# A change to a kernel

A Trainium2 kernel in raw Bass. Each change is traced through the code before it is run; then its result is given, and at the end why.

## The inputs

The reference program's inputs, by name, type and shape:

~~~text
x: float32 [6250, 256]
src: int32 [106250]
dst: int32 [106250]
L0_gnn_W1: float32 [256, 256]
L0_gnn_b1: float32 [256]
L0_gnn_W2: float32 [256, 256]
L0_gnn_b2: float32 [256]
L0_mix_W_qkv: float32 [256, 384]
L0_mix_W_out: float32 [128, 256]
L0_mix_b_out: float32 [256]
L0_ffn_W1: float32 [256, 1024]
L0_ffn_b1: float32 [1024]
L0_ffn_Wg: float32 [1024, 8]
L0_ffn_bg: float32 [8]
L0_ffn_Wd: float32 [8, 1024, 256]
L0_ffn_bd: float32 [8, 256]
L1_gnn_W_self: float32 [256, 256]
L1_gnn_W_neigh: float32 [256, 256]
L1_gnn_b: float32 [256]
L1_mix_w_qkv: float32 [256, 768]
L1_mix_b_qkv: float32 [768]
L1_mix_norm_g: float32 [256]
L1_mix_norm_b: float32 [256]
L1_mix_w_fc1: float32 [256, 768]
L1_mix_b_fc1: float32 [768]
L1_mix_w_fc2: float32 [768, 256]
L1_mix_b_fc2: float32 [256]
L1_ffn_sW1: float32 [256, 256]
L1_ffn_sb1: float32 [256]
L1_ffn_sW2: float32 [256, 128]
L1_ffn_sb2: float32 [128]
L1_ffn_sW3: float32 [128, 256]
L1_ffn_sb3: float32 [256]
L1_ffn_eW1: float32 [4, 256, 128]
L1_ffn_eb1: float32 [4, 128]
L1_ffn_eW2: float32 [4, 128, 64]
L1_ffn_eb2: float32 [4, 64]
L1_ffn_eW3: float32 [4, 64, 256]
L1_ffn_eb3: float32 [4, 256]
L1_ffn_gW: float32 [256, 4]
L1_ffn_gb: float32 [4]
~~~

## The kernel

This version passes the check below. Parts that the changes do not touch are left out, as marked.

~~~python
from contextlib import ExitStack
import concourse.bass as bass
from concourse import mybir
F32 = mybir.dt.float32
BF16 = mybir.dt.bfloat16
I32 = mybir.dt.int32
ALU = mybir.AluOpType
ACT = mybir.ActivationFunctionType
AX = mybir.AxisListType
P = 128
N = 6250
D = 256
E = 106250
T = -(-N // P)
LAST = N - (T - 1) * P
CH = -(-E // P)
CHR = 896
KC = CHR // P
PAD_DST = 8191
RING = 16
VIS = -(-(CH + T - 1) // RING) * RING
VC = CHR // P
HID = 1024
NE = 8
HC = HID // P
REG = (T + 1) * P
JUNK = NE * REG
ZERO = JUNK + P
# ... lines 29 to 32 left out
    def __init__(self, eng, sem, per=0):
        self.eng, self.sem, self.per, self.base, self.k = eng, sem, per, 0, 0
    def tile(self, t):
        assert self.k in (0, self.per)
        self.base, self.k = t * self.per, 0
# ... lines 38 to 42 left out
class Step:
    def __init__(self, sem, depth=2):
        self.sem, self.depth = sem, depth
    def after(self, t):
        return self.sem, t + 1 + self.depth
    def room(self, t):
        return self.sem, t + 1
def tiles(eng, *parts, n=T, unroll=2):
# ... lines 51 to 63 left out
def build(nc, A, out):
    with ExitStack() as ctx:
# ... lines 66 to 68 left out
        def sem(name, keep=False):
            s = nc.alloc_semaphore(name=name)
            if not keep:
                stage_sems.append(s)
            return s
# ... lines 74 to 79 left out
        XN = sb("XN", [P, T * D])
        AR = sb("AR", [P, T * D + T * (D + 1)])
        ACC = AR[:, 0:T * D]
        KV = AR[:, T * D:T * (2 * D + 1)].rearrange("p (t c) -> p t c", c=D + 1)
        KVf = AR[:, T * D:T * (2 * D + 1)]
        R = AR[:, T * D:2 * T * D]
        rows = sb("rows", [P, RING * D])
        wreg = sb("wreg", [P, 3600])
        work = sb("work", [P, 2048])
        mring = sb("mring", [P, 4 * P])
        idx_stage = sb("idx_stage", [P, RING], I32)
        src_idx = sb("src_idx", [P, CHR], I32)
        dst_rel = sb("dst_rel", [P, CHR])
        acc_at = sb("acc_at", [1, CHR], I32)
        slot = sb("slot", [1, T], I32)
        ident = sb("ident", [P, P])
        iota = sb("iota", [P, P])
        one = sb("one", [P, 1])
# ... lines 98 to 102 left out
        dinv = sb("dinv", [P, T])
# ... lines 104 to 106 left out
        gates = sb("gates", [P, 2 * T * NE])
        gate = gates[:, 0:T * NE]
        gtmp = gates[:, T * NE:2 * T * NE]
        gsml = sb("gsml", [P, 2 * T])
        ps = [ctx.enter_context(nc.psum_tensor(f"ps{b}", [P, 512], F32)) for b in range(8)]
        table = [dram(f"table{n}", [T * P, D]) for n in range(3)]
        src_pad, dst_pad = dram("src_pad", [CHR, P], I32), dram("dst_pad", [CHR, P], I32)
        at_dram = dram("at_dram", [CHR], I32)
        h_sorted = dram("h_sorted", [ZERO + P, HID])
        y_sorted = dram("y_sorted", [BLK * P, D])
        pos_f = deg
# ... lines 118 to 129 stand in the diff
            return nc.values_load_multi_w_load_instructions(
                ap, engines=(engine,), min_val=0, max_val=most,
                skip_runtime_bounds_check_because="VectorE clamped these offsets to 0..(T-1)*D before they were stored")[1]
# ... lines 133 to 160 left out
        ones = KVf[:, 7000:7000 + P]
# ... lines 162 to 165 left out
        tot, end, first0, last, cnt0, key, _, _ = (work[:, 1024 + 64 * n:1024 + 64 * n + T] for n in range(8))
# ... lines 167 to 169 left out
        with nc.Block() as block:
            s_x, s_e, s_sp, s_cst, s_iota = (sem(n) for n in ("x_in", "e_in", "e_pad", "consts", "iotas"))
            s_ef, s_et, s_hr, s_lo, s_hd, s_ha, s_hi, s_hm = (sem(n) for n in "ef et high_ready one_lo hi_diff hi_abs one_hi hm".split())
            s_ds, s_tot, s_cv, s_vr, s_vf, s_vt = (sem(n) for n in ("ds", "tot", "cv", "vr", "vf", "vt"))
            s_key, s_srt = sem("sort_key"), sem("sorted")
            s_at, s_ad, s_v0, s_lnf, s_xn, s_ve, s_sl = (sem(n) for n in ("at", "ad", "v0", "lnf", "xn0", "ve", "sl"))
# ... lines 176 to 200 left out
            def _(g):
# ... lines 202 to 224 left out
                for k in range(VC):
                    for a, pad in enumerate((src_pad, dst_pad)):
                        g.indirect_dma_start(out=e_i[:, a, k, :], out_offset=None, in_=pad,
                                             in_offset=bass.IndirectOffsetOnAxis(ap=newton[:, k:k + 1].bitcast(I32), axis=0)
# ... lines 229 to 379 left out
        def col(t):
            return bass.ds(t * D, D)
        xrow = [work[:, b * D:(b + 1) * D] for b in range(2)]
        xT = [work[:, (2 + b) * D:(3 + b) * D] for b in range(2)]
        small = work[:, 1024:2048]
        bias_ps = ps[7]
        def load_bias(sp, dst, src, s):
            sp.dma_start(dst, src.partition_broadcast(P)).then_inc(s, 16)
        def start(eng, *steps):
            for step in steps:
                eng.sem_inc(step.sem, step.depth)
        def steps(prefix, names):
            return [Step(sem(prefix + n)) for n in names.split()]
        def to_table(sp, n, h, s_tab):
            with sp.Fori(0, T) as i:
                sp.wait_ge(*h.after(i))
                sp.dma_start(table[n][bass.ds(i * P, P), :], ACC[:, bass.ds(i * D, D)]).then_inc(s_tab, 16)
            sp.wait_ge(s_tab, T * 16)
        w1kv = wreg[:, 0:1024].rearrange("p (c n) -> p c n", c=2)
        kmax = small[:, 0:P]
        with nc.Block() as block:
# ... lines 401 to 403 left out
            def _(sp):
                sp.dma_start(w1kv[:, :, 0:D], A["L0_gnn_W1"].rearrange("(c p) n -> p c n", p=P)).then_inc(s_w, 16)
                sp.dma_start(w1kv[:, :, D:2 * D], A["L0_mix_W_qkv"][:, P:3 * P].rearrange("(c p) n -> p c n", p=P)).then_inc(s_w, 16)
                to_table(sp, 0, h, s_tab)
            @block.gpsimd
            def _(g):
                g.memset(KV[:, :, D:D + 1], 1.0).then_inc(s_one, 1)
            @block.scalar
            def _(a):
                start(a, row, xt)
                def a_row(t, b):
                    a.wait_ge(*tp.room(t))
                    a.copy(xrow[b], XN[:, col(t)]).then_inc(row.sem, 1)
                def a_xt(t, b):
                    a.wait_ge(*tp.after(t))
                    a.wait_ge(*mm.room(t))
                    a.copy(xT[b], ps[b][:, 0:D]).then_inc(xt.sem, 1)
                tiles(a, (a_row, 0), (a_xt, 0))
            @block.tensor
            def _(pe):
                start(pe, tp, mm)
                pe.wait_ge(s_w, 32)
                def p_tp(t, b):
                    pe.wait_ge(*row.after(t))
                    pe.wait_ge(*xt.room(t))
                    pe.transpose(ps[b][:, 0:P], xrow[b][:, 0:P], ident[:, :])
                    pe.transpose(ps[b][:, P:D], xrow[b][:, P:D], ident[:, :]).then_inc(tp.sem, 1)
                def p_mm(t, b):
                    pe.wait_ge(*xt.after(t))
                    for s in (kv, h, mx):
                        pe.wait_ge(*s.room(t))
                    pe.matmul(ps[2 + b][:, :], xT[b][:, 0:P], w1kv[:, 0, :], start=True, stop=False)
                    pe.matmul(ps[2 + b][:, :], xT[b][:, P:D], w1kv[:, 1, :], start=False, stop=True).then_inc(mm.sem, 1)
                tiles(pe, (p_tp, 0), (p_mm, 1))
            @block.vector
            def _(v):
# ... lines 440 to 442 left out
                def v_h(t, b):
                    v.wait_ge(*mm.after(t))
                    v.tensor_scalar(ACC[:, col(t)], ps[2 + b][:, 0:D], dinv[:, bass.ds(t, 1)], None, ALU.mult).then_inc(h.sem, 1)
# ... lines 446 to 456 left out
        g0 = wreg[:, 1024:1536].rearrange("p (c n) -> p c n", c=2)
        w2 = wreg[:, 1536:2048].rearrange("p (c n) -> p c n", c=2)
        wqT, m1 = wreg[:, 2048:2304], wreg[:, 2304:2560]
        cbd, cT = small[:, 4 * P:5 * P], small[:, 5 * P:6 * P]
        with nc.Block() as block:
            sub, ex, cx = steps("c_", "sub ex cx")
            s_w, s_v, s_p, s_a = sem("c_w"), sem("c_v"), sem("c_p"), sem("c_a")
            @block.sync
            def _(sp):
                sp.dma_start(wq, A["L0_mix_W_qkv"][:, 0:P].rearrange("(c p) n -> p c n", p=P)).then_inc(s_w, 16)
                sp.dma_start(wout, A["L0_mix_W_out"]).then_inc(s_w, 16)
                sp.dma_start(w2, A["L0_gnn_W2"].rearrange("(c p) n -> p c n", p=P)).then_inc(s_w, 16)
                sp.wait_ge(s_w, 48)
            @block.scalar
            def _(a):
                start(a, ex)
                def a_ex(t, b):
                    a.wait_ge(*sub.after(t))
                    a.wait_ge(*cx.room(t))
                    a.activation(erow[b], KV[:, bass.ds(t, 1), 0:P].rearrange("p t c -> p (t c)"), ACT.Exp).then_inc(ex.sem, 1)
                tiles(a, (a_ex, 0))
# ... lines 478 to 501 left out
            def _(v):
# ... lines 503 to 511 left out
                tiles(v, (v_sub, 0))
# ... lines 513 to 520 left out
                v.wait_ge(s_p, 5)
                link(v.tensor_copy(cT, ps[4][:, 0:P]))
                v.wait_ge(s_p, 6)
# ... lines 524 to 704 stand in the diff
        bgr, i8 = wreg[:, 3136:3144], wreg[:, 3144:3152]
        ltri = wreg[:, 3152:3152 + P]
        ones = wreg[:, 3280:3280 + P]
# ... lines 708 to 711 left out
        WD = AR[:, WD0:WD0 + NE * HC * D]
        bdtab = AR[:, WD0 + NE * HC * D:WD0 + NE * HC * D + NE * D]
        hr = [AR[:, WD0 + NE * HC * D + b * HID:WD0 + NE * HC * D + (b + 1) * HID] for b in range(3)]
# ... lines 715 to 720 stand in the diff
        s_wd = sem("s_wd")
        gate3 = gate.rearrange("p (t e) -> p t e", e=NE)
# ... lines 723 to 743 stand in the diff
            if k == 0:
                return v.bn_stats(st, x)
            if k == 1:
# ... lines 747 to 763 left out
        s_gr = [sem(f"f_g{u}") for u in range(RING // 2)]
        s_mv, s_av, s_abs, s_hot = (sem("f_" + n) for n in "visit added abs hot".split())
        srow, ftp, fxt, ffm, fhb, fgl, ft8, fht, flg, fsl, fpf, fps = (
            Step(sem("f_" + n), 1) for n in "srow tp xt mm hb gl t8 ht lg sl pf pos".split())
        s_w, s_k, s_kc, s_ns, s_sl, s_ps = (sem("f_" + n) for n in "w k kc norm route place".split())
        s_sc = [sem(f"f_sc{b}") for b in range(3)]
        NS = NORM + 3
        with nc.Block() as block:
            @block.sync
            def _(sp):
                load_bias(sp, b_row, A["L0_gnn_b2"], s_w)
                sp.dma_start(ff1, A["L0_ffn_W1"].rearrange("(c p) n -> p c n", p=P)).then_inc(s_w, 16)
                sp.dma_start(wg, A["L0_ffn_Wg"].rearrange("(k p) n -> p k n", p=P)).then_inc(s_w, 16)
                load_bias(sp, b1row, A["L0_ffn_b1"], s_w)
                load_bias(sp, bgr, A["L0_ffn_bg"], s_w)
                sp.wait_ge(s_w, 5 * 16)
# ... lines 780 to 783 left out
            def _(g):
                g.memset(ltri, 1.0).then_inc(s_k, 1)
                g.memset(ones, 1.0).then_inc(s_k, 1)
                g.memset(valid, 1.0).then_inc(s_k, 1)
                g.memset(junk_row, 0.0).then_inc(s_k, 1)
                g.iota(idx_stage[:, 4:5], pattern=[[0, 1]], base=0, channel_multiplier=1).then_inc(s_k, 1)
                g.iota(idx_stage[:, 8:16], pattern=[[REG, NE]], base=0, channel_multiplier=0).then_inc(s_k, 1)
                g.wait_ge(s_k, 6)
                g.affine_select(out=ltri, in_=ltri, compare_op=ALU.is_gt, fill=0.0, base=0, pattern=[[1, P]],
                                channel_multiplier=-1).then_inc(s_k, 1)
                g.affine_select(out=valid[:, T - 1:T], in_=valid[:, T - 1:T], compare_op=ALU.is_gt, fill=0.0, base=LAST,
                                pattern=[[0, 1]], channel_multiplier=-1).then_inc(s_k, 1)
                def visit(x):
                    u = x % RING
                    if x >= RING and x % 2 == 0:
                        g.wait_ge(s_mv, x + 2 - RING)
                    g.indirect_dma_start(out=rows[:, u * D:(u + 1) * D], out_offset=None, in_=table[1],
# ... lines 801 to 807 stand in the diff
                                             in_=hr[f % 3], in_offset=None).then_inc(s_sc[f % 3], 16)
                turns(0, T + 4, side, visit)
                for b in range(3):
                    g.wait_ge(s_sc[b], 16 * ((T - 1 - b) // 3 + 1))
            @block.scalar
            def _(a):
                start(a, fgl, fht)
                def one_hot(Q):
                    if Q >= 3:
                        a.wait_ge(s_mv, 4 * Q - 8)
                    for k in range(4):
                        a.activation(hot[Q % 3][:, k * P:(k + 1) * P], iota[:, :], ACT.Abs, scale=-1.0,
                                     bias=dst_rel[:, 4 * Q + k:4 * Q + k + 1]).then_inc(s_abs, 1)
                    a.wait_ge(s_abs, 4 * Q + 4)
                    a.activation(hot[Q % 3], hot[Q % 3], ACT.Relu, scale=-1.0, bias=one[:, :]).then_inc(s_hot, 1)
                def visit(x):
                    if x % 4 == 3 and x // 4 + 2 < VIS // 4:
# ... lines 825 to 838 stand in the diff
            @block.tensor
            def _(pe):
                start(pe, ftp, ffm, ft8, flg, fpf)
                pe.wait_ge(s_k, 8)
                def visit(x):
                    Q = x // 4
# ... lines 845 to 894 stand in the diff
                start(v, srow, fxt, fhb, fsl, fps)
                link = Chain(v, s_kc)
                held = {}
# ... lines 898 to 900 left out
                link(v.tensor_scalar(i8, iota[:, 0:NE], -1.0, float(NE), ALU.mult, ALU.add))
# ... lines 902 to 904 left out
                def visit(x):
                    if x % RING == 0:
                        held["cols"] = loads(mybir.EngineType.DVE, acc_at[0:1, x:x + RING], (T - 1) * D)
                    if x % 2 == 1:
                        v.wait_ge(s_mv, x + 1)
                        for y in (x - 1, x):
# ... lines 911 to 917 stand in the diff
                    if k > 0 or s > 0:
                        v.wait_ge(s_ns, NS * s + k)
                    if k == 0:
                        t = tile_of(s)
                        held["x"] = XN[:, bass.ds(t * D, D)]
                        v.wait_ge(s_w, 5 * 16)
                        v.wait_ge(s_av, bound(s + 1) if s < T - 1 else VIS)
                        v.scalar_tensor_tensor(zbuf, ACC[:, bass.ds(t * D, D)], dinv[:, bass.ds(t, 1)], b_row, ALU.mult,
                                               ALU.add).then_inc(s_ns, 1)
                    elif k == 1:
                        v.scalar_tensor_tensor(held["x"], zbuf, 0.0, held["x"], ALU.max, ALU.add).then_inc(s_ns, 1)
                    elif k < NORM + 2:
                        norm(v, k - 2, held["x"], n_stats, n_w).then_inc(s_ns, 1)
                    else:
                        v.wait_ge(*ftp.room(s))
                        v.tensor_scalar(f_row, held["x"], n_w[:, 0:1], n_w[:, 3:4], ALU.subtract, ALU.mult).then_inc(s_ns, 1)
                        v.wait_ge(s_ns, NS * s + NS)
                        v.sem_inc(srow.sem, 1)
                def route(f, k):
                    v.wait_ge(s_sl, 6 * f + k)
                    if k == 0:
                        v.wait_ge(*flg.after(f))
                        v.wait_ge(*fpf.room(f))
                        v.tensor_tensor(l8, ps[7][:, 0:NE], bgr, ALU.add).then_inc(s_sl, 1)
                    if k == 1:
                        v.tensor_copy(gate[:, bass.ds(tile_of(f) * NE, NE)], l8)
# ... lines 944 to 948 left out
                    if k == 4:
                        if f < T - 1:
                            v.tensor_scalar(sel8, key8, km, None, ALU.is_equal).then_inc(s_sl, 1)
                        else:
                            v.tensor_scalar(sel8, key8, km, valid[:, T - 1:T], ALU.is_equal, ALU.mult).then_inc(s_sl, 1)
                    if k == 5:
                        v.tensor_copy(gtmp[:, bass.ds(tile_of(f) * NE, NE)], sel8).then_inc(s_sl, 1)
                        v.wait_ge(s_sl, 6 * f + 6)
                        v.sem_inc(fsl.sem, 1)
                def place(f, k):
                    v.wait_ge(s_ps, 5 * f + k)
                    if k == 0:
                        v.wait_ge(*fpf.after(f))
                        v.tensor_tensor(rnk8, ps[7][:, NE:2 * NE], cnt, ALU.add).then_inc(s_ps, 1)
                    if k == 1:
                        v.scalar_tensor_tensor(key8, rnk8, 1.0, sel8, ALU.mult, ALU.mult, accum_out=posv).then_inc(s_ps, 1)
# ... lines 965 to 971 left out
                    if k == 4:
                        v.tensor_copy(pos_f[:, bass.ds(tile_of(f), 1)], idx_stage[:, f % 3:f % 3 + 1]).then_inc(s_ps, 1)
                        v.wait_ge(s_ps, 5 * f + 5)
                        v.sem_inc(fps.sem, 1)
                def side(i, q):
# ... lines 977 to 1001 stand in the diff
        NG = 4
        zrow = rows[:, 0:HID]
        tail_i = idx_stage[:, 0:NE]
        ecol = small[:, 600:664]
        bt = [ecol[:, 8 * q:8 * q + 8] for q in range(4)]
        bcol = [ecol[:, 32 + q:33 + q] for q in range(8)]
        btab = [rows[0:1, 3 * HID + q * P:3 * HID + q * P + P].bitcast(I32) for q in range(3)]
        with nc.Block() as block:
            s_v, s_a, s_ti, s_z, s_zt, s_bt, s_bp = (sem("g_" + n) for n in "v a ti z zt bt bp".split())
            mxg, sm = gsml[:, 0:T], gsml[:, T:2 * T]
            @block.sync
            def _(sp):
# ... lines 1014 to 1016 left out
                load_bias(sp, bdtab, A["L0_ffn_bd"].rearrange("e n -> (e n)"), s_wd)
                sp.wait_ge(s_z, 1)
# ... lines 1019 to 1021 left out
            def _(g):
                g.memset(zrow, 0.0).then_inc(s_z, 1)
                g.wait_ge(s_z, 1)
                g.wait_ge(s_ti, 1)
                for e in range(NE):
                    g.indirect_dma_start(out=h_sorted, out_offset=bass.IndirectOffsetOnAxis(ap=tail_i[:, e:e + 1], axis=0),
# ... lines 1028 to 1030 left out
            def _(a):
                a.wait_ge(s_a, 1)
                a.activation(gate, gate, ACT.Exp).then_inc(s_a, 1)
            @block.tensor
            def _(pe):
                pe.wait_ge(s_bp, 1)
                for q in range(3):
                    pe.transpose(ps[0][0:1, q * P:(q + 1) * P], bcol[4 + q], ident[:, :]).then_inc(s_bp, 1)
# ... lines 1039 to 1088 left out
        with nc.Block() as block:
# ... lines 1090 to 1094 left out
            def _(sp):
                def s_h(t, b):
                    at = sp.value_load(hoff[0:1, bass.ds(t, 1)], min_val=0, max_val=ZERO)
# ... lines 1098 to 1106 left out
            def _(a):
                start(a, c2)
                def a_c(t, b):
                    a.wait_ge(*t8.after(t))
                    a.wait_ge(*ex.room(t))
                    a.copy(bT[b][:, 512:1024], ps[2 * b + 1][:, :]).then_inc(c2.sem, 1)
                tiles(a, (a_c, 0), n=BLK)
# ... lines 1114 to 1149 left out
        U = AR[:, T * D:]
# ... lines 1151 to 1160 left out
        hot = [U[:, 3840 + 512 * q:3840 + 512 * (q + 1)] for q in range(4)]
# ... lines 1162 to 1165 left out
        f_row, f_xT = U[:, 9728:9984], U[:, 9984:10240]
# ... lines 1167 to 1255 left out
                def p_tp(t, b):
                    pe.wait_ge(*row.after(t))
                    pe.wait_ge(*xt.room(t))
                    pe.transpose(ps[b % 2][:, 0:P], x3[b][:, 0:P], ident[:, :])
                    pe.transpose(ps[b % 2][:, P:D], x3[b][:, P:D], ident[:, :]).then_inc(tp.sem, 1)
# ... lines 1261 to 1327 left out
            def _(g):
                g.memset(ACC, 0.0).then_inc(s_z3, 1)
                g.memset(rows[:, 3072:3328], 0.0).then_inc(s_z3, 1)
                g.memset(nval, float(N)).then_inc(s_z3, 1)
            @block.scalar
            def _(a):
                a.wait_ge(s_v, 13)
                for c in range(2):
                    a.activation(att[:, c, :], att[:, c, :], ACT.Exp, bias=nmx[:, c:c + 1], scale=64.0 ** -0.5).then_inc(s_a, 1)
# ... lines 1337 to 1412 left out
        s_gr = [sem(f"j_g{u}") for u in range(RING // 2)]
        s_mv, s_av, s_abs, s_hota, s_hotv = (sem("j_" + n) for n in "visit added abs hot_a hot_v".split())
        row, tp, xt, gm, w2s, mh, tn, hx, f1, f2, o = (Step(sem("j_" + n), 1) for n in "row tp xt gm w2 mh tn hx f1 f2 o".split())
        s_gl = sem("j_gl")
        srow, ftp, fxt, gt, lg, e1, pr, e2, l1a, l1, r1, l2, wg, wt, wtc, bw, mu, r2, l3, ad = (
            Step(sem("n_" + n), 1) for n in "srow ftp fxt gt lg e1 pr e2 l1a l1 r1 l2 wg wt wtc bw mu r2 l3 ad".split())
# ... lines 1419 to 1437 left out
            def _(g):
                for x in range(VIS):
                    u = x % RING
                    if x >= RING and x % 2 == 0:
                        g.wait_ge(s_mv, x + 2 - RING)
                    g.indirect_dma_start(out=rows[:, u * D:(u + 1) * D], out_offset=None, in_=table[2],
                                         in_offset=bass.IndirectOffsetOnAxis(ap=src_idx[:, x:x + 1], axis=0)).then_inc(s_gr[u // 2], 16)
# ... lines 1445 to 1510 left out
                def visit(x):
                    if x % 8 == 0 and x // 4 + 2 < VIS // 4:
                        one_hot(x // 4 + 2)
# ... lines 1514 to 1621 left out
                def one_hot(Q):
                    if Q >= 4:
                        v.wait_ge(s_mv, 4 * Q - 12)
                    v.tensor_tensor(hot[Q % 4].rearrange("p (k n) -> p k n", n=P), iota[:, :].unsqueeze(1).broadcast_to([P, 4, P]),
                                    dst_rel[:, 4 * Q:4 * Q + 4].unsqueeze(2).broadcast_to([P, 4, P]), ALU.is_equal).then_inc(s_hotv, 1)
# ... lines 1627 to 1638 left out
                def tile_of(t):
                    return loads(mybir.EngineType.DVE, slot[0:1, t:t + 1], T - 1)[0]
# ... lines 1641 to 1781 left out
~~~

## The check

Each version is built for the chip and then run in the instruction-level simulator with its race detector on. The run must end, and the outputs must be finite and agree with the reference within bounds. A version can fail by a data race, a semaphore race, a deadlock, NaN or inf, wrong values, a read of memory that it has not written, or a refusal by the build. The simulator fills memory that was never written with NaN and refuses most reads of bytes that still belong to an earlier tile.

## Change 1, to the kernel above

~~~diff
--- before.py
+++ after.py
@@ -118,12 +118,7 @@
         pos_all = sb("pos_all", [P, T], I32)
         prob = sb("prob", [P, T])
         s_pool0 = sem("s_pool0", keep=True)
-        s_mm = sem("s_mm", keep=True)
-        s_ac = sem("s_ac", keep=True)
-        s_ab = sem("s_ab", keep=True)
-        s_m = sem("s_m", keep=True)
         s_go = sem("s_go", keep=True)
-        s_g = [sem(f"s_g{u}", keep=True) for u in range(RING)]
         def bc(ap, parts=P):
             return ap.partition_broadcast(parts)
         def loads(engine, ap, most):
@@ -524,181 +519,174 @@
                 link(v.tensor_copy(m1, ps[5][:, 0:D]))
                 v.wait_ge(s_p, 8)
                 link(v.tensor_copy(wreg[:, 1024:1536], ps[6][:, :]))
-        def aggregate(phase, tab, sync=None, side=None):
-            mats = (mring[:, :], gates[:, 0:4 * P])
-            base = phase * VIS
-            def of(name, eng):
-                return side[name](eng) if side and name in side else lambda u, work: None
-            def work_of(i):
-                return [i - n if 0 <= i - n < T else None for n in range(4)] if side else [None] * 4
-            with nc.Block() as block:
-                if sync:
-                    block.sync(sync)
-                @block.scalar
-                def _(a):
-                    extra = of("scalar", a)
-                    for q in range(VIS // 4):
-                        extra(4 * q % RING, work_of(4 * q // RING))
-                        m = mats[q % 2]
-                        if base + 4 * q > 4:
-                            a.wait_ge(s_mm, base + 4 * q - 4)
-                        for k in range(4):
-                            a.activation(m[:, k * P:(k + 1) * P], iota[:, :], ACT.Abs, scale=-1.0,
-                                         bias=dst_rel[:, 4 * q + k:4 * q + k + 1]).then_inc(s_ab, 1)
-                        a.wait_ge(s_ab, base + 4 * q + 4)
-                        a.activation(m, m, ACT.Relu, scale=-1.0, bias=one[:, :]).then_inc(s_m, 1)
-                @block.gpsimd
-                def _(g):
-                    for x in range(VIS):
-                        if x % 4 == 0 and base + x >= RING:
-                            g.wait_ge(s_mm, base + x + 4 - RING)
-                            g.sem_inc(s_go, 1)
-                        u = x % RING
-                        g.indirect_dma_start(out=rows[:, u * D:(u + 1) * D], out_offset=None, in_=tab,
-                                             in_offset=bass.IndirectOffsetOnAxis(ap=src_idx[:, x:x + 1], axis=0)
-                                             ).then_inc(s_g[u], 16)
-                @block.tensor
-                def _(pe):
-                    extra = of("tensor", pe)
-                    for x in range(VIS):
-                        u, at = x % RING, base + x
-                        extra(u, work_of(x // RING))
-                        pe.wait_ge(s_g[u], at // RING * 16 + 16)
-                        if u % 4 == 0:
-                            pe.wait_ge(s_m, at // 4 + 1)
-                        if at >= 4:
-                            pe.wait_ge(s_ac, at - 3)
-                        pe.matmul(ps[u % 4][:, 0:D], mats[u // 4 % 2][:, u % 4 * P:(u % 4 + 1) * P], rows[:, u * D:(u + 1) * D],
-                                  start=True, stop=True).then_inc(s_mm, 1)
-                @block.vector
-                def _(v):
-                    extra = of("vector", v)
-                    for x in range(VIS):
-                        u, at = x % RING, base + x
-                        extra(u, work_of(x // RING))
-                        if u == 0:
-                            cols = loads(mybir.EngineType.DVE, acc_at[0:1, x:x + RING], (T - 1) * D)
-                        v.wait_ge(s_mm, at + 1)
-                        if at > 0:
-                            v.wait_ge(s_ac, at)
-                        acc = ACC[:, bass.ds(cols[u], D)]
-                        v.tensor_tensor(acc, acc, ps[u % 4][:, 0:D], ALU.add).then_inc(s_ac, 1)
-                        if u == RING - 1:
-                            extra(RING, work_of(x // RING))
+        QN = 18
+        def bound(i):
+            return 0 if i <= 0 else min(VIS, -(-(VIS - 1) * i // (T - 1))) if i < T - 1 else VIS
+        def turns(first, last, side, visit):
+            for i in range(first, last):
+                x0, x1 = bound(i), bound(i + 1)
+                for q in range(max(x1 - x0, QN)):
+                    if q < QN:
+                        side(i, q)
+                    if x0 + q < x1:
+                        visit(x0 + q)
+                side(i, QN)
+        def has(t):
+            return 0 <= t < T
         b_row, b_row2 = bias_rows[:, 0:D], bias_rows[:, D:2 * D]
-        s_r0 = sem("r_in", keep=True)
         Rt = R.rearrange("p (t d) -> p t d", d=D)
-        def fetch_x(sp):
-            sp.wait_ge(s_z, 1)
-            for q in range(4):
-                sp.dma_start(Rt[:, 12 * q:12 * q + 12, :],
-                             A["x"][12 * q * P:12 * (q + 1) * P, :].rearrange("(t p) d -> p t d", p=P)).then_inc(s_r0, 16)
-            sp.dma_start(Rt[0:LAST, T - 1, :], A["x"][(T - 1) * P:N, :]).then_inc(s_r0, 16)
-            load_bias(sp, b_row, A["L0_gnn_b1"], s_r0)
-            load_bias(sp, b_row2, A["L0_mix_b_out"], s_r0)
-            sp.wait_ge(s_r0, 7 * 16)
-        s_z = sem("r_zero")
+        r_row, r_xT = work[:, 0:D], work[:, 2 * D:3 * D]
+        b_z = gates[:, 512:768]
+        b_x1, b_xT = work[:, D:2 * D], work[:, 3 * D:4 * D]
+        hot = [mring[:, :], gates[:, 0:4 * P], work[:, 1024:1536], work[:, 1536:2048]]
+        s_gr = [sem(f"b_g{u}") for u in range(RING // 2)]
+        s_mv, s_av, s_abs, s_hot = (sem("b_" + n) for n in "visit added abs hot".split())
+        row, tp, xt, gm, rb, r, bz, bx1, bw, btp, bxt, bmm, bh = (
+            Step(sem("b_" + n), 1) for n in "row tp xt gm rb r z x1 w btp bxt mm h".split())
+        s_x, s_tab, s_z = sem("b_x"), sem("b_tab"), sem("b_zero")
+        banks = [0, 1, 2, 3, 5, 6]
+        def pair(x):
+            return ps[banks[x // 2 % len(banks)]][:, x % 2 * D:(x % 2 + 1) * D]
         with nc.Block() as block:
+            @block.sync
+            def _(sp):
+                sp.wait_ge(s_z, 1)
+                for q in range(4):
+                    sp.dma_start(Rt[:, 12 * q:12 * q + 12, :],
+                                 A["x"][12 * q * P:12 * (q + 1) * P, :].rearrange("(t p) d -> p t d", p=P)).then_inc(s_x, 16)
+                sp.dma_start(Rt[0:LAST, T - 1, :], A["x"][(T - 1) * P:N, :]).then_inc(s_x, 16)
+                load_bias(sp, b_row, A["L0_gnn_b1"], s_x)
+                load_bias(sp, b_row2, A["L0_mix_b_out"], s_x)
+                for s in range(T):
+                    sp.wait_ge(*bh.after(s))
+                    t = loads(mybir.EngineType.SP, slot[0:1, s:s + 1], T - 1)[0]
+                    sp.dma_start(table[1][bass.ds(t * P, P), :], ACC[:, bass.ds(t * D, D)]).then_inc(s_tab, 16)
+                sp.wait_ge(s_tab, T * 16)
             @block.gpsimd
             def _(g):
                 g.memset(R[:, (T - 1) * D:T * D], 0.0).then_inc(s_z, 1)
-        r_row, r_xT = xrow[0], xT[0]
-        row, tp, xt, gm, rb, r = [Step(sem("r_" + n), 1) for n in "row tp xt gm rb r".split()]
-        def mix_scalar(a):
-            start(a, row, xt)
-            def side(u, work):
-                t0 = work[0]
-                if u == 0 and t0 is not None:
-                    a.wait_ge(*tp.room(t0))
-                    a.copy(r_row, XN[:, col(t0)]).then_inc(row.sem, 1)
-                if u == 8 and t0 is not None:
-                    a.wait_ge(*tp.after(t0))
-                    a.wait_ge(*gm.room(t0))
-                    a.copy(r_xT, ps[4][:, 0:D]).then_inc(xt.sem, 1)
-            return side
-        def mix_tensor(pe):
-            start(pe, tp, gm)
-            def side(u, work):
-                t0 = work[0]
-                if u == 5 and t0 is not None:
-                    pe.wait_ge(*row.after(t0))
-                    pe.wait_ge(*r.room(t0))
-                    pe.transpose(ps[4][:, 0:P], r_row[:, 0:P], ident[:, :])
-                    pe.transpose(ps[4][:, P:D], r_row[:, P:D], ident[:, :]).then_inc(tp.sem, 1)
-                if u == 13 and t0 is not None:
-                    pe.wait_ge(*xt.after(t0))
-                    for c in range(2):
-                        ins = pe.matmul(ps[4][:, 0:D], r_xT[:, c * P:(c + 1) * P], g0[:, c, :], start=c == 0, stop=c == 1)
-                    ins.then_inc(gm.sem, 1)
-            return side
-        def mix_vector(v):
-            start(v, rb, r)
-            def side(u, work):
-                t0 = work[0]
-                if u == 9 and t0 is not None:
-                    v.wait_ge(s_r0, 7 * 16)
-                    v.tensor_tensor(R[:, col(t0)], R[:, col(t0)], b_row2, ALU.add).then_inc(rb.sem, 1)
-                if u == RING and t0 is not None:
-                    v.wait_ge(*gm.after(t0))
-                    v.wait_ge(*rb.after(t0))
-                    v.tensor_tensor(R[:, col(t0)], R[:, col(t0)], ps[4][:, 0:D], ALU.add).then_inc(r.sem, 1)
-            return side
-        aggregate(0, table[0], fetch_x, side=dict(scalar=mix_scalar, tensor=mix_tensor, vector=mix_vector))
-        x1 = [small[:, b * D:(b + 1) * D] for b in range(2)]
-        with nc.Block() as block:
-            tp, xt, mm, z, w1, h, wr = steps("b_", "tp xt mm z x1 h wr")
-            s_tab, s_b = sem("b_tab"), sem("b_bias")
-            @block.sync
-            def _(sp):
-                to_table(sp, 1, h, s_tab)
-            @block.gpsimd
-            def _(g):
-                start(g, wr)
-                def g_wr(t, b):
-                    g.wait_ge(*w1.after(t))
-                    g.tensor_tensor(XN[:, col(t)], x1[b], R[:, col(t)], ALU.add).then_inc(wr.sem, 1)
-                tiles(g, (g_wr, 0))
+                for x in range(VIS):
+                    u = x % RING
+                    if x >= RING and x % 2 == 0:
+                        g.wait_ge(s_mv, x + 2 - RING)
+                    g.indirect_dma_start(out=rows[:, u * D:(u + 1) * D], out_offset=None, in_=table[0],
+                                         in_offset=bass.IndirectOffsetOnAxis(ap=src_idx[:, x:x + 1], axis=0)).then_inc(s_gr[u // 2], 16)
             @block.scalar
             def _(a):
-                start(a, xt)
-                def a_xt(t, b):
-                    a.wait_ge(*tp.after(t))
-                    a.wait_ge(*mm.room(t))
-                    a.copy(xT[b], ps[b][:, 0:D]).then_inc(xt.sem, 1)
-                tiles(a, (a_xt, 0))
+                start(a, row, xt, bxt)
+                def one_hot(Q):
+                    if Q >= 4:
+                        a.wait_ge(s_mv, 4 * Q - 12)
+                    for k in range(4):
+                        a.activation(hot[Q % 4][:, k * P:(k + 1) * P], iota[:, :], ACT.Abs, scale=-1.0,
+                                     bias=dst_rel[:, 4 * Q + k:4 * Q + k + 1]).then_inc(s_abs, 1)
+                    a.wait_ge(s_abs, 4 * Q + 4)
+                    a.activation(hot[Q % 4], hot[Q % 4], ACT.Relu, scale=-1.0, bias=one[:, :]).then_inc(s_hot, 1)
+                def visit(x):
+                    if x % 4 == 3 and x // 4 + 3 < VIS // 4:
+                        one_hot(x // 4 + 3)
+                def side(i, q):
+                    m, s = i, i - 1
+                    if q == 0 and has(m):
+                        t = loads(mybir.EngineType.Activation, slot[0:1, m:m + 1], T - 1)[0]
+                        a.wait_ge(*tp.room(m))
+                        a.copy(r_row, XN[:, bass.ds(t * D, D)]).then_inc(row.sem, 1)
+                    if q == 7 and has(m):
+                        a.wait_ge(*tp.after(m))
+                        a.wait_ge(*gm.room(m))
+                        a.copy(r_xT, ps[4][:, 0:D]).then_inc(xt.sem, 1)
+                    if q == 9 and has(s):
+                        a.wait_ge(*btp.after(s))
+                        a.wait_ge(*bmm.room(s))
+                        a.copy(b_xT, ps[7][:, 0:D]).then_inc(bxt.sem, 1)
+                for Q in range(3):
+                    one_hot(Q)
+                turns(0, T + 1, side, visit)
             @block.tensor
             def _(pe):
-                start(pe, tp, mm)
-                def p_tp(t, b):
-                    pe.wait_ge(*w1.after(t))
-                    pe.wait_ge(*xt.room(t))
-                    pe.transpose(ps[b][:, 0:P], x1[b][:, 0:P], ident[:, :])
-                    pe.transpose(ps[b][:, P:D], x1[b][:, P:D], ident[:, :]).then_inc(tp.sem, 1)
-                def p_mm(t, b):
-                    pe.wait_ge(*xt.after(t))
-                    pe.wait_ge(*h.room(t))
-                    pe.matmul(ps[2 + b][:, 0:D], xT[b][:, 0:P], w2[:, 0, :], start=True, stop=False)
-                    pe.matmul(ps[2 + b][:, 0:D], xT[b][:, P:D], w2[:, 1, :], start=False, stop=True).then_inc(mm.sem, 1)
-                tiles(pe, (p_tp, 0), (p_mm, 1))
+                start(pe, tp, gm, btp, bmm)
+                def visit(x):
+                    Q = x // 4
+                    if x % 4 == 0:
+                        pe.wait_ge(s_hot, Q + 1)
+                    if x % 2 == 0:
+                        if x >= 2 * len(banks):
+                            pe.wait_ge(s_av, x + 2 - 2 * len(banks))
+                        pe.wait_ge(s_gr[x % RING // 2], x // RING * 32 + 32)
+                    pe.matmul(pair(x), hot[Q % 4][:, x % 4 * P:(x % 4 + 1) * P], rows[:, x % RING * D:(x % RING + 1) * D],
+                              start=True, stop=True).then_inc(s_mv, 1)
+                def side(i, q):
+                    m, s = i, i - 1
+                    if q == 3 and has(m):
+                        pe.wait_ge(*row.after(m))
+                        pe.wait_ge(*xt.room(m))
+                        pe.transpose(ps[4][:, 0:P], r_row[:, 0:P], ident[:, :])
+                        pe.transpose(ps[4][:, P:D], r_row[:, P:D], ident[:, :]).then_inc(tp.sem, 1)
+                    if q == 5 and has(s):
+                        pe.wait_ge(*bx1.after(s))
+                        pe.wait_ge(*bxt.room(s))
+                        pe.transpose(ps[7][:, 0:P], b_x1[:, 0:P], ident[:, :])
+                        pe.transpose(ps[7][:, P:D], b_x1[:, P:D], ident[:, :]).then_inc(btp.sem, 1)
+                    if q == 11 and has(m):
+                        pe.wait_ge(*xt.after(m))
+                        pe.wait_ge(*r.room(m))
+                        for c in range(2):
+                            ins = pe.matmul(ps[4][:, D:2 * D], r_xT[:, c * P:(c + 1) * P], g0[:, c, :], start=c == 0, stop=c == 1)
+                        ins.then_inc(gm.sem, 1)
+                    if q == 13 and has(s):
+                        pe.wait_ge(*bxt.after(s))
+                        pe.wait_ge(*bh.room(s))
+                        for c in range(2):
+                            ins = pe.matmul(ps[7][:, D:2 * D], b_xT[:, c * P:(c + 1) * P], w2[:, c, :], start=c == 0, stop=c == 1)
+                        ins.then_inc(bmm.sem, 1)
+                turns(0, T + 1, side, visit)
             @block.vector
             def _(v):
-                start(v, z, w1, h)
-                v.tensor_copy(bias_ps[:, 0:D], b_row).then_inc(s_b, 1)
-                v.wait_ge(s_b, 1)
-                def v_z(t, b):
-                    v.wait_ge(*w1.room(t))
-                    v.scalar_tensor_tensor(ps[4 + b][:, 0:D], ACC[:, col(t)], dinv[:, bass.ds(t, 1)], bias_ps[:, 0:D],
-                                           ALU.mult, ALU.add).then_inc(z.sem, 1)
-                def v_x1(t, b):
-                    v.wait_ge(*z.after(t))
-                    v.wait_ge(*tp.room(t))
-                    v.wait_ge(*wr.room(t))
-                    v.scalar_tensor_tensor(x1[b], ps[4 + b][:, 0:D], 0.0, XN[:, col(t)], ALU.max, ALU.add).then_inc(w1.sem, 1)
-                def v_h(t, b):
-                    v.wait_ge(*mm.after(t))
-                    v.wait_ge(*z.after(t))
-                    v.tensor_scalar(ACC[:, col(t)], ps[2 + b][:, 0:D], dinv[:, bass.ds(t, 1)], None, ALU.mult).then_inc(h.sem, 1)
-                tiles(v, (v_z, 0), (v_x1, 1), (v_h, 3))
+                start(v, rb, r, bz, bx1, bw, bh)
+                held = {}
+                def visit(x):
+                    if x % RING == 0:
+                        held["cols"] = loads(mybir.EngineType.DVE, acc_at[0:1, x:x + RING], (T - 1) * D)
+                    if x % 2 == 1:
+                        v.wait_ge(s_mv, x + 1)
+                        for y in (x - 1, x):
+                            acc = ACC[:, bass.ds(held["cols"][y % RING], D)]
+                            if y > 0:
+                                v.wait_ge(s_av, y)
+                            v.tensor_tensor(acc, acc, pair(y), ALU.add).then_inc(s_av, 1)
+                def tile_of(t):
+                    return loads(mybir.EngineType.DVE, slot[0:1, t:t + 1], T - 1)[0]
+                def side(i, q):
+                    m, s = i, i - 1
+                    if q == 1 and has(s):
+                        held["s"] = tile_of(s)
+                        v.wait_ge(s_x, 7 * 16)
+                        v.wait_ge(s_av, bound(s + 1) if s < T - 1 else VIS)
+                        v.wait_ge(*bx1.after(s - 1))
+                        v.scalar_tensor_tensor(b_z, ACC[:, bass.ds(held["s"] * D, D)], dinv[:, bass.ds(held["s"], 1)], b_row, ALU.mult,
+                                               ALU.add).then_inc(bz.sem, 1)
+                    if q == 2 and has(s):
+                        v.wait_ge(*bz.after(s))
+                        v.wait_ge(*btp.room(s))
+                        v.wait_ge(*bw.room(s))
+                        v.scalar_tensor_tensor(b_x1, b_z, 0.0, XN[:, bass.ds(held["s"] * D, D)], ALU.max, ALU.add).then_inc(bx1.sem, 1)
+                    if q == 6 and has(s):
+                        v.wait_ge(*bx1.after(s))
+                        v.wait_ge(*r.after(s))
+                        v.tensor_tensor(XN[:, bass.ds(held["s"] * D, D)], b_x1, R[:, bass.ds(held["s"] * D, D)], ALU.add).then_inc(bw.sem, 1)
+                    if q == 10 and has(m):
+                        held["m"] = tile_of(m)
+                        v.wait_ge(s_x, 7 * 16)
+                        v.tensor_tensor(R[:, bass.ds(held["m"] * D, D)], R[:, bass.ds(held["m"] * D, D)], b_row2, ALU.add).then_inc(rb.sem, 1)
+                    if q == 15 and has(m):
+                        v.wait_ge(*gm.after(m))
+                        v.wait_ge(*rb.after(m))
+                        v.tensor_tensor(R[:, bass.ds(held["m"] * D, D)], R[:, bass.ds(held["m"] * D, D)], ps[4][:, D:2 * D], ALU.add).then_inc(r.sem, 1)
+                    if q == 17 and has(s):
+                        v.wait_ge(*bmm.after(s))
+                        v.tensor_scalar(ACC[:, bass.ds(held["s"] * D, D)], ps[7][:, D:2 * D], dinv[:, bass.ds(held["s"], 1)], None,
+                                        ALU.mult).then_inc(bh.sem, 1)
+                turns(0, T + 1, side, visit)
         ff1 = wreg[:, 0:2048].rearrange("p (c n) -> p c n", c=2)
         b1row = wreg[:, 2048:2048 + HID]
         wg = wreg[:, 3072:3072 + HC * NE].rearrange("p (k n) -> p k n", n=NE)
@@ -715,6 +703,7 @@
         hT = AR[:, WD0 + NE * HC * D + 3 * HID:WD0 + NE * HC * D + 4 * HID]
         f_row, f_xT, zbuf = work[:, 0:D], work[:, D:2 * D], work[:, 1536:1536 + D]
         hot = [mring[:, :], work[:, 512:1024], work[:, 1024:1536]]
+        banks = [0, 1, 2, 5, 6]
         l8, key8, sel8, rnk8 = (work[:, 1792 + 8 * q:1800 + 8 * q] for q in range(4))
         m1x, km, posv = (work[:, 1824 + q:1825 + q] for q in range(3))
         n_stats, n_w = newton[:, 0:6], gsml[:, 8:16]
@@ -723,21 +712,7 @@
         gtmp3 = gtmp.rearrange("p (t e) -> p t e", e=NE)
         def expert(e):
             return (e + NE // 2) % NE
-        QN = 18
         NORM = 14
-        def bound(i):
-            return 0 if i <= 0 else min(VIS, -(-(VIS - 1) * i // (T - 1))) if i < T - 1 else VIS
-        def turns(first, last, side, visit):
-            for i in range(first, last):
-                x0, x1 = bound(i), bound(i + 1)
-                for q in range(max(x1 - x0, QN)):
-                    if q < QN:
-                        side(i, q)
-                    if x0 + q < x1:
-                        visit(x0 + q)
-                side(i, QN)
-        def has(t):
-            return 0 <= t < T
         def norm(v, k, x, st, w):
             mean, dev, var, r, z = (w[:, q:q + 1] for q in range(5))
             ri, vi = r.bitcast(I32), var.bitcast(I32)
@@ -801,7 +776,7 @@
                                          in_offset=bass.IndirectOffsetOnAxis(ap=src_idx[:, x:x + 1], axis=0)).then_inc(s_gr[u // 2], 16)
                 def side(i, q):
                     f = i - 4
-                    if q == 6 and has(f):
+                    if q == 16 and has(f):
                         g.wait_ge(*fps.after(f))
                         g.wait_ge(*fgl.after(f))
                         g.indirect_dma_start(out=h_sorted, out_offset=bass.IndirectOffsetOnAxis(ap=idx_stage[:, f % 3:f % 3 + 1], axis=0),
@@ -825,14 +800,14 @@
                         one_hot(x // 4 + 2)
                 def side(i, q):
                     f = i - 2
-                    if q == 9 and has(f):
+                    if q == 10 and has(f):
                         a.wait_ge(*fhb.after(f))
                         a.activation(hr[f % 3], hr[f % 3], ACT.Gelu).then_inc(fgl.sem, 1)
-                    if q == 12 and has(f):
+                    if q == 15 and has(f):
                         a.wait_ge(*ft8.after(f))
                         a.wait_ge(*flg.room(f))
-                        a.copy(hT[:, 0:512], ps[5][:, :])
-                        a.copy(hT[:, 512:1024], ps[6][:, :]).then_inc(fht.sem, 1)
+                        a.copy(hT[:, 0:512], ps[3][:, :])
+                        a.copy(hT[:, 512:1024], ps[4][:, :]).then_inc(fht.sem, 1)
                 one_hot(0)
                 one_hot(1)
                 turns(0, T + 3, side, visit)
@@ -845,50 +820,48 @@
                     if x % 4 == 0:
                         pe.wait_ge(s_hot, Q + 1)
                     if x % 2 == 0:
-                        if x >= 4:
-                            pe.wait_ge(s_av, x - 2)
+                        if x >= 2 * len(banks):
+                            pe.wait_ge(s_av, x + 2 - 2 * len(banks))
                         pe.wait_ge(s_gr[x % RING // 2], x // RING * 32 + 32)
-                    pe.matmul(ps[x // 2 % 2][:, x % 2 * D:(x % 2 + 1) * D], hot[Q % 3][:, x % 4 * P:(x % 4 + 1) * P],
+                    pe.matmul(pair(x), hot[Q % 3][:, x % 4 * P:(x % 4 + 1) * P],
                               rows[:, x % RING * D:(x % RING + 1) * D], start=True, stop=True).then_inc(s_mv, 1)
                 def side(i, q):
                     f = i - 2
-                    if not has(f):
-                        return
-                    if q == 1:
+                    if q == 0 and has(f):
                         pe.wait_ge(*srow.after(f))
                         pe.wait_ge(*fxt.room(f))
-                        pe.transpose(ps[2][:, 0:P], f_row[:, 0:P], ident[:, :])
-                        pe.transpose(ps[2][:, P:D], f_row[:, P:D], ident[:, :]).then_inc(ftp.sem, 1)
-                    if q == 4:
-                        pe.wait_ge(s_w, 5 * 16)
-                        pe.wait_ge(*fxt.after(f))
-                        pe.wait_ge(*fhb.room(f))
-                    if 4 <= q <= 7:
-                        h, c = (q - 4) // 2, q % 2
-                        ins = pe.matmul(ps[3 + h][:, :], f_xT[:, c * P:(c + 1) * P], ff1[:, c, h * 512:(h + 1) * 512],
-                                        start=c == 0, stop=c == 1)
-                        if q == 7:
+                        pe.transpose(ps[7][:, D:D + P], f_row[:, 0:P], ident[:, :])
+                        pe.transpose(ps[7][:, D + P:2 * D], f_row[:, P:D], ident[:, :]).then_inc(ftp.sem, 1)
+                    if q in (5, 6) and has(f):
+                        h = q - 5
+                        if h == 0:
+                            pe.wait_ge(s_w, 5 * 16)
+                            pe.wait_ge(*fxt.after(f))
+                            pe.wait_ge(*fht.room(f))
+                        for c in range(2):
+                            ins = pe.matmul(ps[3 + h][:, :], f_xT[:, c * P:(c + 1) * P], ff1[:, c, h * 512:(h + 1) * 512],
+                                            start=c == 0, stop=c == 1)
+                        if h == 1:
                             ins.then_inc(ffm.sem, 1)
-                    if q in (10, 11):
-                        if q == 10:
+                    if q == 8 and has(f - 1):
+                        pe.wait_ge(*fsl.after(f - 1))
+                        pe.matmul(ps[7][:, NE:2 * NE], ltri, sel8, start=True, stop=True)
+                        pe.matmul(ps[7][:, 2 * NE:3 * NE], ones, sel8, start=True, stop=True).then_inc(fpf.sem, 1)
+                    if q in (12, 13) and has(f):
+                        if q == 12:
                             pe.wait_ge(*fgl.after(f))
-                            pe.wait_ge(*fht.room(f))
-                        for k in range(4 * (q - 10), 4 * (q - 9)):
-                            ins = pe.transpose(ps[5 + k // 4][:, k % 4 * P:(k % 4 + 1) * P], hr[f % 3][:, k * P:(k + 1) * P], ident[:, :])
-                        if q == 11:
+                        for k in range(4 * (q - 12), 4 * (q - 11)):
+                            ins = pe.transpose(ps[3 + k // 4][:, k % 4 * P:(k % 4 + 1) * P], hr[f % 3][:, k * P:(k + 1) * P], ident[:, :])
+                        if q == 13:
                             ins.then_inc(ft8.sem, 1)
-                    if q in (14, 15):
-                        if q == 14:
+                    if q in (17, QN) and has(f):
+                        if q == 17:
                             pe.wait_ge(*fht.after(f))
                             pe.wait_ge(*fps.room(f))
-                        for k in range(4 * (q - 14), 4 * (q - 13)):
+                        for k in range(4 * (q - 17), 4 * (q - 16)):
                             ins = pe.matmul(ps[7][:, 0:NE], hT[:, k * P:(k + 1) * P], wg[:, k, :], start=k == 0, stop=k == HC - 1)
-                        if q == 15:
+                        if q == QN:
                             ins.then_inc(flg.sem, 1)
-                    if q == QN:
-                        pe.wait_ge(*fsl.after(f))
-                        pe.matmul(ps[7][:, NE:2 * NE], ltri, sel8, start=True, stop=True)
-                        pe.matmul(ps[7][:, 2 * NE:3 * NE], ones, sel8, start=True, stop=True).then_inc(fpf.sem, 1)
                 turns(0, T + 3, side, visit)
             @block.vector
             def _(v):
@@ -911,7 +884,7 @@
                             acc = ACC[:, bass.ds(held["cols"][y % RING], D)]
                             if y > 0:
                                 v.wait_ge(s_av, y)
-                            v.tensor_tensor(acc, acc, ps[x // 2 % 2][:, y % 2 * D:(y % 2 + 1) * D], ALU.add).then_inc(s_av, 1)
+                            v.tensor_tensor(acc, acc, pair(y), ALU.add).then_inc(s_av, 1)
                 def tile_of(t):
                     return loads(mybir.EngineType.DVE, slot[0:1, t:t + 1], T - 1)[0]
                 def residual(s, k):
@@ -977,25 +950,25 @@
                     s, f = i - 1, i - 2
                     if 1 <= q <= NS and has(s):
                         residual(s, q - 1)
-                    if q in (1, 2) and has(f - 1):
-                        for k in range(2 * q - 2, 3 * q - 1):
+                    if q in (3, 4) and has(f - 1):
+                        for k in range(3 * (q - 3), 3 * (q - 2)):
+                            route(f - 1, k)
+                    if q in (11, 12) and has(f - 1):
+                        for k in range(2 * q - 22, 3 * q - 31):
                             place(f - 1, k)
                     if not has(f):
                         return
                     if q == 3:
                         v.wait_ge(*ftp.after(f))
                         v.wait_ge(*ffm.room(f))
-                        v.tensor_copy(f_xT, ps[2][:, 0:D]).then_inc(fxt.sem, 1)
-                    if q == 8:
+                        v.tensor_copy(f_xT, ps[7][:, D:2 * D]).then_inc(fxt.sem, 1)
+                    if q == 9:
                         v.wait_ge(*ffm.after(f))
                         v.wait_ge(*ft8.room(f))
                         if f >= 3:
                             v.wait_ge(s_sc[f % 3], 16 * (f // 3))
                         v.tensor_tensor(hr[f % 3][:, 0:512], ps[3][:, :], b1row[:, 0:512], ALU.add)
                         v.tensor_tensor(hr[f % 3][:, 512:1024], ps[4][:, :], b1row[:, 512:1024], ALU.add).then_inc(fhb.sem, 1)
-                    if q in (16, 17):
-                        for k in range(3 * (q - 16), 3 * (q - 15)):
-                            route(f, k)
                 turns(0, T + 3, side, visit)
         def wide(x, n):
             return x.unsqueeze(2).broadcast_to([P, T, n])
~~~

### Trace

1. Hunks in order.
- H1 drops `s_mm`, `s_ac`, `s_ab`, `s_m`, `s_g`; `s_go` stays.
- H2 replaces `aggregate(0, ...)`, the zeroing block and the `b_` block by one block with `turns`. It touches `hot[0..3]`, `b_z`, `b_x1`, `b_xT`, `pair(x)` over banks 0,1,2,3,5,6, and ps[4], ps[7]. Tiles come through `slot`.
- H3 rebinds `banks = [0, 1, 2, 5, 6]`.
- H4 moves the definitions of `QN`, `bound`, `turns`, `has` upward.
- H5 moves the f-block scatter to q 16.
- H6 moves Gelu to q 10; the `hT` copies move to q 15 and read ps[3], ps[4].
- H7, TensorE: `pair(x)`, f_row transposes into ps[7][:, D:2D], ffm and ft8 both in ps[3], ps[4], fpf moved to the next turn at q 8, flg at q 17 and 18.
- H8, H9, VectorE: `pair(y)`, route at q 3,4 of the next turn, place at q 11,12, fxt reads ps[7][:, D:2D], fhb at q 9.

2. Numbers. T = 49, CH = 831, VIS = 880. With depth 1, `after(t)` is t+2 (item t done) and `room(t)` is t+1 (item t-1 done). `bound(1)` = 19, `bound(48)` = 880. Turns hold 18 or 19 visits, and side(i, 18) comes after the turn's visits. Waits removed with the old blocks: `s_r0`, `s_b`, `wr`, `z`, `w1` and the barriers. The increment of `s_go` goes too; no printed line waits on it.

3. H2 SBUF ranges. `gates` is 784 wide: hot[1] is 0:512, `b_z` is 512:768. In `work`: r_row 0:256, b_x1 256:512, r_xT 512:768, b_xT 768:1024, hot[2..3] 1024:2048. hot[2..3] alias `small` (`cbd`, `cT`), whose printed uses lie in other blocks. `b_row`, `b_row2` and R come from 7 DMAs, waited as 112 before the first read. The last tile's tail is memset before the DMAs through `s_z`.

4. H2 visits. Each pair of gathers gives `s_gr` 32, and TensorE waits for `x // RING * 32 + 32`, so the full count. Slot reuse waits for `s_mv >= x + 2 - RING`: x = 16 needs 2. Bank reuse at x = 12 waits for `s_av >= 2`, the two adds out of bank 0. VectorE reads a pair only after `s_mv >= x + 1`. one_hot(4) waits for `s_mv >= 4`, which covers the readers of hot[0]. The last call is x = 867, Q = 219. Closed.

5. H2 bank ps[4]. Does the gm write into [D:2D] meet ScalarE's read of [0:D]? gm waits for `xt.after(m)`. Does tp(m+1) meet VectorE's read r(m)? tp waits for `row.after(m+1)` and `xt.room`, not for `r`. TensorE's visits close it only in part. tp(m+1) stands at q 3, after visit x0+2, whose wait is `s_av >= x - 10`, about add x0-9 of the previous turn, position q 9 or 10. r(m) stands at q 15, later than that. `row(m+1)` waits only for `tp.room`. ScalarE order: row(m+1) follows bxt(m-1), which waits for btp(m-1), so no VectorE q 15 is implied. In turn m+1 `bx1.after(m)` is waited at q 5, after tp. The bytes differ (D:2D against 0:D) but the bank is the same. The Trainium skill, "PSUM — Partial Sum Buffer", states that two engines on one bank and quadrant collide even on disjoint columns. So tp(1) and r(0) are an unordered pair on bank 4.

6. Test with m = 0. r(0) is at VectorE turn 0, q 15, after the adds for visits 12, 13. TensorE before tp(1) runs visits up to 21. The last even one is 20, waiting for `s_av >= 10`. Add 9 precedes r(0) on VectorE, so nothing is implied. one_hot waits go only to `s_mv`. The gathers wait only on `s_mv`. The pair stays open, and ScalarE's xt(1) read at q 7 waits only for tp(1) and gm(0).

7. H2 bank ps[7]. btp(s+1) waits for `bx1.after(s+1)`, which VectorE issues after bh(s). That is queue order on VectorE: strict FIFO, with bz(s+1) and a semaphore wait in between. bmm waits for `bh.room`. This one is ordered through the VectorE chain.

8. H2 values. ACC tile s is read after `s_av >= bound(s+1)`. It is overwritten by bh, then stored by SP after `bh.after(s)`. That visits past the bound leave slot s alone depends on the lines that build `slot` and `acc_at`, which are left out. row(s) reads XN before bw(s) through tp, xt, gm, r. ACC tiles hold h afterwards, as in the old `v_h`.

9. H2 deadlock. VectorE's bz(s) at q 1 needs only its own earlier adds. With bound 19, visit 18 is even and its add is issued at visit 19, which is q 0 of turn 1, before side q 1. The count reaches 20 ≥ 19. `bx1.after(-1)` is 1, met by `start`. The side waits point to lower q. No cycle appears.

10. H7 to H9, ps[3] and ps[4]. ffm(f) waits for `fht.room(f)`, so after the copies of f-1. ft8(f) waits for fgl, which follows fhb, the reader of ffm. fht waits for ft8. Ordered. Five banks: x = 10 waits for `s_av >= 2`, correct.

11. H7 to H9, ps[7] with four users.
- ftp(f), turn i q 0, follows flg(f-1) on TensorE and waits for `srow.after(f)`. srow comes from VectorE q 17 of the previous turn, after place(f-2).
- route(f-1, 0) reads ps[7][:, 0:NE] after fxt(f) at q 3, which waited for ftp.
- fpf(f-1) at q 8 waits for fsl, which follows both reads.
- flg(f) waits for `fps.room(f)`, so place(f-1) is complete.
- flg's group spans q 17 and 18 with no other `start=True` in bank 7 between.
This bank is ordered throughout.

12. Other moved items. `sel8`: route(f) waits for `fpf.room(f)`, and place(f-1) precedes it on VectorE. `idx_stage[:, f % 3]` and `hr`: the scatter of f is at turn f+4, q 16; fhb(f+3) waits on `s_sc`, and place(f+3) follows it. The loops run to i = 51, so f-1 = 48 is routed and placed. GpSimd runs to i = 52. The scatter needs place(f) from turn f+3. Closed.

13. Weighing. Counts, shapes and data dependences close. One pair remains: the transposes `tp(m+1)` into ps[4][:, 0:D] against VectorE's read of ps[4][:, D:2D] in r(m). The old code held `r.room` before its transposes; the new code holds it only before gm. The bytes are disjoint, so the values are safe, and a report depends on the bank being tracked as a unit. The lack of order holds on every schedule from m = 0 on. The forecast is a PSUM bank conflict on bank 4, with a pass as the alternative.

Verdict before the run: it fails with a data race (chance of passing: 42 in 100).

### Result

The version failed with a data race.

~~~text
PsumBankConflict: PSUM bank conflict (core 0): DVE READ(ps4) and the earlier PE WRITE(ps4) both use PSUM bank 4, partitions 0-31, and nothing orders them: the earlier instruction is PE instruction #1142 and engine DVE is only synchronized with PE instructions through #1132.
Prior Instruction I-7626 :  PE Matmult out=[dt.float32@ps4_set+128:[[512, 128], [1, 128]]] in=[dt.float32@ident_set:[[128, 128], [1, 128]], dt.float32@work_set+128:[[2048, 128], [1, 128]]] start_tensor_calc=True stop_tensor_calc=True is_transpose=True tile_size=(128, 128) tile_position=(0, 0)  update:S[b_tp]++1
Current Instruction I-10475 : DVE TensorTensor wait:S[b_rb]>=2 out=[dt.float32@AR_set:R[DVE_tmp_10445][[25137, 128], [1, 256]]] in=[dt.float32@AR_set:R[DVE_tmp_10445][[25137, 128], [1, 256]], dt.float32@ps4_set+256:[[512, 128], [1, 256]]] op=AluOpType.add  update:S[b_r]++1
~~~

## Trying a fix

Step 5 names it: I-7626, PE #1142, is tp(1)'s second transpose; I-10475, waiting `b_rb` >= 2, is r(0), synchronized only through #1132. `r.room(m)` belongs before the transposes. Step 11 errs likewise: route(f-1) precedes fxt(f) at q 3, leaving ftp(f) unordered in ps[7].

~~~diff
--- before.py
+++ after.py
@@ -621,4 +621,5 @@
                         pe.wait_ge(*row.after(m))
                         pe.wait_ge(*xt.room(m))
+                        pe.wait_ge(*r.room(m))
                         pe.transpose(ps[4][:, 0:P], r_row[:, 0:P], ident[:, :])
                         pe.transpose(ps[4][:, P:D], r_row[:, P:D], ident[:, :]).then_inc(tp.sem, 1)
@@ -911,4 +912,5 @@
                     if k == 0:
                         v.wait_ge(*flg.after(f))
+                        v.wait_ge(*ftp.after(min(f + 1, T - 1)))
                         v.wait_ge(*fpf.room(f))
                         v.tensor_tensor(l8, ps[7][:, 0:NE], bgr, ALU.add).then_inc(s_sl, 1)
~~~

tp(m) now follows r(m-1), which stands at q 15 of the previous turn and needs no later TensorE work, so no cycle arises. route(f) now reads ps[7] after ftp(f+1), which needs only srow(f+1) and fxt(f); the next write, fpf(f), waits for fsl(f). The `min` covers the last tile. Remaining risk lies in ACC padding visits and left-out lines, which could hide another fault. Chance of passing: 77 in 100.

The patched version passed the check.

The pass confirms the two added waits together; neither was run alone, and the patched version was not run on a chip. The patch cures the bank-4 fault and gives up tp(m)'s overlap with r(m-1).

"leaving ftp(f) unordered" is too wide: a visit's `s_mv` wait orders it through turn 47. "needs only srow(f+1) and fxt(f)" omits queue order behind flg(f). By the printed waits, placing the `f_xT` copy before `route` would also order that pair.

## Why change 1 failed

Two engines that touch one PSUM bank and quadrant need an order even when their columns differ; so the Trainium skill, "PSUM — Partial Sum Buffer", states. Before the change, `pe.wait_ge(*r.room(t0))` stood ahead of the transposes and gave that order.

A chip is exposed too: if the two overlap, that page gives `PSUM_COLLISION`, status 1004, and mostly wrong data for the reader (not run).

The trace in hindsight. Steps 5 and 6 decided it; the message settles step 13's doubt about bank tracking.

Step 2, "Turns hold 18 or 19 visits": turns from 48 hold 0.

Step 6, "one_hot waits go only to `s_mv`": they also wait on `s_abs`.

Step 11, "after fxt(f) at q 3": at q 3 the code calls `route(f - 1, k)` before the `f_xT` copy.

Step 11, "This bank is ordered throughout", and step 13, "One pair remains": in turns 48 to 50, which have no visits, `route(f - 1, 0)` is unordered against ftp(f) in bank 7. No run shows that conflict. The patched version orders the pair by the wait for `ftp.after(min(f + 1, T - 1))` in `route`.

Step 9, bz "needs only its own earlier adds": it also waits on `s_x` and `bx1.after(s - 1)`; and the `room` waits can point to a higher q of an earlier turn, not only "to lower q".

Step 13, "the values are safe": colliding reads mostly return wrong data. Its "One pair" also leaves out ScalarE's bank-4 read in xt(m+1) against VectorE's in r(m); the wait added before tp(m+1) orders that pair too.

Step 8 rested on left-out lines, step 7 on queue order.

To carry over. When two results are packed into halves of one PSUM bank, check that any two accesses to one quadrant of it by different engines are ordered one way or the other, a read against a read included, whichever half each uses. Repeat the check for turns without visits, where incidental waits vanish.
